# Softmax-numerator scratch buffer in the attention step of a fused attention, routing and mixture-FFN kernel with hand-placed semaphores

A Trainium2 kernel in raw Bass, reviewed for correctness before it was run.

## The reference

~~~python
import numpy as np
import jax
import jax.numpy as jnp
def _softmax(x, axis=-1):
    return jax.nn.softmax(x, axis=axis)
def _gelu(x):
    return jax.nn.gelu(x, approximate=True)
def _silu(x):
    return jax.nn.silu(x)
def _sigmoid(x):
    return jax.nn.sigmoid(x)
def _layernorm(x, axis=-1, eps=1e-05):
    m = jnp.mean(x, axis=axis, keepdims=True)
    v = jnp.var(x, axis=axis, keepdims=True)
    return (x - m) / jnp.sqrt(v + eps)
def _scatter_add(tgt, idx, src, axis=0):
    return tgt.at[idx].add(src)
def _segment_sum(src, seg, n):
    return jax.ops.segment_sum(src, seg, n)
kernel_name = 'mk_seq_postln_d1_jaxref_r4_1a6f00'
def setup_inputs(seed: int=0):
    np.random.seed(seed)
    _w = jnp.asarray
    def _L0_attn_setup():
        import jax, jax.numpy as jnp
        import numpy as np
        DIM = 256
        HEADS = 1
        HDIM = DIM // HEADS
        INNER = 16
        B, L = (2, 1024)
        ROPE_BASE = 32.0
        def _apply_rope(x, pos, base):
            d = x.shape[-1]
            inv_freq = base ** (-jnp.arange(0, d, 2, dtype=jnp.float32) / d)
            ang = pos[:, None].astype(jnp.float32) * inv_freq
            emb = jnp.concatenate([ang, ang], axis=-1)
            cos = jnp.cos(emb)[None, :, None, :].astype(x.dtype)
            sin = jnp.sin(emb)[None, :, None, :].astype(x.dtype)
            x1, x2 = (x[..., :d // 2], x[..., d // 2:])
            rot = jnp.concatenate([-x2, x1], axis=-1)
            return x * cos + rot * sin
        key = jax.random.key(seed)
        ks = jax.random.split(key, 7)
        hidden_states = jax.random.normal(ks[0], (B, L, DIM), dtype=jnp.float32)
        Wq = jax.random.normal(ks[1], (DIM, DIM), dtype=jnp.float32) * 0.02
        Wk = jax.random.normal(ks[2], (DIM, DIM), dtype=jnp.float32) * 0.02
        fc1_w = jax.random.normal(ks[3], (INNER, 1), dtype=jnp.float32) * 0.1
        fc1_b = jax.random.normal(ks[4], (INNER,), dtype=jnp.float32) * 0.1
        fc2_w = jax.random.normal(ks[5], (DIM, INNER), dtype=jnp.float32) * 0.1
        fc2_b = jax.random.normal(ks[6], (DIM,), dtype=jnp.float32) * 0.1
        return {'hidden_states': hidden_states, 'Wq': Wq, 'Wk': Wk, 'fc1_w': fc1_w, 'fc1_b': fc1_b, 'fc2_w': fc2_w, 'fc2_b': fc2_b}
    _L0_attn_in = _L0_attn_setup()
    def _L0_ffn_setup():
        import jax, jax.numpy as jnp
        import numpy as np
        TAU = 1.0
        K_ROUTE = 3
        EPS = 1e-08
        def _route_combine_weights(x_addr, U, k, tau):
            z = x_addr @ U.T
            topv, topi = jax.lax.top_k(z, k)
            w = jax.nn.softmax(topv / (tau + EPS), axis=1)
            N, L = z.shape
            rows = jnp.arange(N)[:, None]
            return jnp.zeros((N, L), z.dtype).at[rows, topi].add(w)
        def _mixture(inp, C, W):
            L = W.shape[0]
            y = jnp.zeros((inp.shape[0], W.shape[1]), inp.dtype)
            for e in range(L):
                y = y + C[:, e:e + 1] * (inp @ W[e].T)
            return y
        key = jax.random.key(seed)
        ks = jax.random.split(key, 8)
        B, T, D_in, H, D_out, L, d_addr = (8, 2048, 256, 256, 256, 12, 64)
        def unit_rows(k, L_, d_):
            U = jax.random.normal(k, (L_, d_), dtype=jnp.float32)
            U = U - U.mean(axis=1, keepdims=True)
            return U / (jnp.linalg.norm(U, axis=1, keepdims=True) + EPS)
        def norm_tape(k, shape):
            W = jax.random.normal(k, shape, dtype=jnp.float32)
            n = jnp.sqrt(jnp.sum(W * W, axis=tuple(range(1, W.ndim)), keepdims=True)) + 1e-12
            return W / n
        x = jax.random.normal(ks[0], (B, T, D_in), dtype=jnp.float32)
        P_w = jax.random.normal(ks[1], (d_addr, D_in), dtype=jnp.float32) / np.sqrt(D_in)
        U1 = unit_rows(ks[2], L, d_addr)
        U2 = unit_rows(ks[3], L, d_addr)
        U3 = unit_rows(ks[4], L, d_addr)
        W1 = norm_tape(ks[5], (L, H, D_in))
        W2 = norm_tape(ks[6], (L, D_out, H))
        b2 = norm_tape(ks[7], (L, D_out))
        return {'x': x, 'P_w': P_w, 'U1': U1, 'U2': U2, 'U3': U3, 'W1': W1, 'W2': W2, 'b2': b2}
    _L0_ffn_in = _L0_ffn_setup()
    _d = {'L0_attn_hidden_states': _L0_attn_in['hidden_states'], 'L0_attn_Wq': _L0_attn_in['Wq'], 'L0_attn_Wk': _L0_attn_in['Wk'], 'L0_attn_fc1_w': _L0_attn_in['fc1_w'], 'L0_attn_fc1_b': _L0_attn_in['fc1_b'], 'L0_attn_fc2_w': _L0_attn_in['fc2_w'], 'L0_attn_fc2_b': _L0_attn_in['fc2_b'], 'L0_ffn_P_w': _L0_ffn_in['P_w'], 'L0_ffn_U1': _L0_ffn_in['U1'], 'L0_ffn_U2': _L0_ffn_in['U2'], 'L0_ffn_U3': _L0_ffn_in['U3'], 'L0_ffn_W1': _L0_ffn_in['W1'], 'L0_ffn_W2': _L0_ffn_in['W2'], 'L0_ffn_b2': _L0_ffn_in['b2']}
    _x0 = _d['L0_attn_hidden_states']
    _d['L0_attn_hidden_states'] = jax.random.normal(jax.random.fold_in(jax.random.key(seed), 1), (8, 512, 256), dtype=_x0.dtype)
    del _x0
    return _d
def reference(L0_attn_hidden_states, L0_attn_Wq, L0_attn_Wk, L0_attn_fc1_w, L0_attn_fc1_b, L0_attn_fc2_w, L0_attn_fc2_b, L0_ffn_P_w, L0_ffn_U1, L0_ffn_U2, L0_ffn_U3, L0_ffn_W1, L0_ffn_W2, L0_ffn_b2):
    def _L0_attn_ref(hidden_states, Wq, Wk, fc1_w, fc1_b, fc2_w, fc2_b):
        import jax, jax.numpy as jnp
        import numpy as np
        DIM = 256
        HEADS = 1
        HDIM = DIM // HEADS
        INNER = 16
        B, L = (2, 1024)
        ROPE_BASE = 32.0
        def _apply_rope(x, pos, base):
            d = x.shape[-1]
            inv_freq = base ** (-jnp.arange(0, d, 2, dtype=jnp.float32) / d)
            ang = pos[:, None].astype(jnp.float32) * inv_freq
            emb = jnp.concatenate([ang, ang], axis=-1)
            cos = jnp.cos(emb)[None, :, None, :].astype(x.dtype)
            sin = jnp.sin(emb)[None, :, None, :].astype(x.dtype)
            x1, x2 = (x[..., :d // 2], x[..., d // 2:])
            rot = jnp.concatenate([-x2, x1], axis=-1)
            return x * cos + rot * sin
        b, l, _ = hidden_states.shape
        q = (hidden_states @ Wq.T).reshape(b, l, HEADS, HDIM).astype(jnp.bfloat16)
        k = (hidden_states @ Wk.T).reshape(b, l, HEADS, HDIM).astype(jnp.bfloat16)
        pos = jnp.arange(l)
        q = _apply_rope(q, pos, ROPE_BASE)
        k = _apply_rope(k, pos, ROPE_BASE)
        scores = jnp.einsum('bqhd,bkhd->bhqk', q.astype(jnp.float32), k.astype(jnp.float32)) / HDIM ** 0.5
        causal = jnp.tril(jnp.ones((l, l), dtype=bool))
        exp_qk = jnp.where(causal[None, None], jnp.exp(scores), 0.0)
        o = jnp.swapaxes(exp_qk.sum(axis=-1), 1, 2)
        o = jax.nn.relu(o @ fc1_w.T + fc1_b)
        return o @ fc2_w.T + fc2_b
    def _L0_ffn_ref(x, P_w, U1, U2, U3, W1, W2, b2):
        import jax, jax.numpy as jnp
        import numpy as np
        TAU = 1.0
        K_ROUTE = 3
        EPS = 1e-08
        def _route_combine_weights(x_addr, U, k, tau):
            z = x_addr @ U.T
            topv, topi = jax.lax.top_k(z, k)
            w = jax.nn.softmax(topv / (tau + EPS), axis=1)
            N, L = z.shape
            rows = jnp.arange(N)[:, None]
            return jnp.zeros((N, L), z.dtype).at[rows, topi].add(w)
        def _mixture(inp, C, W):
            L = W.shape[0]
            y = jnp.zeros((inp.shape[0], W.shape[1]), inp.dtype)
            for e in range(L):
                y = y + C[:, e:e + 1] * (inp @ W[e].T)
            return y
        B, T, D = x.shape
        xf = x.reshape(B * T, D)
        xa = xf @ P_w.T
        C1 = _route_combine_weights(xa, U1, K_ROUTE, TAU)
        C2 = _route_combine_weights(xa, U2, K_ROUTE, TAU)
        C3 = _route_combine_weights(xa, U3, K_ROUTE, TAU)
        h = jax.nn.gelu(_mixture(xf, C1, W1), approximate=False)
        y = _mixture(h, C2, W2) + C3 @ b2
        return y.reshape(B, T, -1)
    x = L0_attn_hidden_states
    x = _layernorm(x + _L0_attn_ref(x, L0_attn_Wq, L0_attn_Wk, L0_attn_fc1_w, L0_attn_fc1_b, L0_attn_fc2_w, L0_attn_fc2_b), axis=-1)
    x = _layernorm(x + _L0_ffn_ref(x, L0_ffn_P_w, L0_ffn_U1, L0_ffn_U2, L0_ffn_U3, L0_ffn_W1, L0_ffn_W2, L0_ffn_b2), axis=-1)
    return x
_drawn_inputs = setup_inputs
def setup_inputs(seed=0):
    import zlib
    import numpy as np
    out = dict(_drawn_inputs(seed))
    spreads = {}
    factors = {'L0_attn_Wq': 8.0,
     'L0_attn_Wk': 8.0,
     'L0_attn_fc1_b': 26.051,
     'L0_ffn_U1': 8.0,
     'L0_ffn_U2': 8.0,
     'L0_ffn_W1': 8.0,
     'L0_ffn_W2': 8.0,
     'L0_attn_fc2_b': 7.102}
    for name, (base, spread) in spreads.items():
        noise = np.random.default_rng([zlib.crc32(name.encode()), seed]).standard_normal(out[name].shape)
        drawn = base * np.exp(spread * noise) if base else spread * noise
        out[name] = jnp.asarray(drawn.astype(out[name].dtype))
    for name, factor in factors.items():
        out[name] = (out[name] * factor).astype(out[name].dtype)
    return out
~~~

## The kernel before

This version failed with a data race:

~~~text
RaceCondition: Single-core race (core 0)
WRITE(expd) without proper synchronization with prior op WRITE(expd) which is Activation instruction #10, but this WRITE is only synchronized with Activation instructions through #9.
Prior Instruction I-335 : ACT Activation wait:S[score_done]>=1 out=[dt.bfloat16@expd_set:[[512, 128], [1, 128]], dt.float32@o_set:[[8, 128], [4, 1]]] in=[dt.float32@bank2_set:[[512, 128], [1, 128]], 0, 0.0625, 0] func=ActivationFunctionType.Exp  update:S[exp_done]++1
Current Instruction I-337 : ACT Activation wait:S[score_done]>=2 out=[dt.bfloat16@expd_set:[[512, 128], [1, 256]], dt.float32@o_set+1:[[8, 128], [4, 1]]] in=[dt.float32@bank3_set:[[512, 128], [1, 256]], 0, 0.0625, 0] func=ActivationFunctionType.Exp  update:S[exp_done]++1
~~~

~~~python
from contextlib import ExitStack
import numpy as np
import concourse.bass as bass
from concourse import mybir
ALU = mybir.AluOpType
ACT = mybir.ActivationFunctionType
AX = mybir.AxisListType
ENGINE = mybir.EngineType
F32 = mybir.dt.float32
F16 = mybir.dt.float16
BF16 = mybir.dt.bfloat16
I32 = mybir.dt.int32
U32 = mybir.dt.uint32
P = 128
DIM = 256
NC = DIM // P
NSEQ, SEQ = 8, 512
TPS = SEQ // P
NT = NSEQ * TPS
INNER = 16
PAD = 32
NE = 12
NS = NE + 1
TOPK = 3
NR = 3
NM = 2
REC = 4
NREC = NE // TOPK
GROUPS = TPS * NM
EPS = 1e-5
MASKED = -1e30
ROPE_BASE = 32.0
C_COS, C_SIN = 0, SEQ
C_IDENT = 2 * SEQ
C_MASK = C_IDENT + P
C_TRI = C_MASK + P
C_PICK = C_TRI + GROUPS * NE
C_EVEC = C_PICK + GROUPS * NREC * REC
C_ONES = C_EVEC + 1
NCONST = C_ONES + 1
def shape_constants():
    half = DIM // 2
    inv = np.float32(ROPE_BASE) ** (-np.arange(0, DIM, 2, dtype=np.float32) / np.float32(DIM))
    ang = np.arange(SEQ, dtype=np.float32)[:, None] * inv.astype(np.float32)
    c = np.zeros((P, NCONST), np.float32)
    assert half == P
    c[:, C_COS:C_COS + SEQ] = np.cos(ang).T
    c[:, C_SIN:C_SIN + SEQ] = np.sin(ang).T
    c[:, C_IDENT:C_IDENT + P] = np.eye(P)
    q, k = np.arange(P)[:, None], np.arange(P)[None, :]
    c[:, C_MASK:C_MASK + P] = np.where(k > q, MASKED, 0.0)
    n = GROUPS * NE
    i, j = np.arange(n)[:, None], np.arange(n)[None, :]
    c[:n, C_TRI:C_TRI + n] = (i // NE == j // NE) & (i <= j)
    place = np.array([[g * TOPK + r + 1 for r in range(REC)] for g in range(NREC)]).reshape(-1)
    place[place > NE] = -1
    for g in range(GROUPS):
        c[:n, C_PICK + g * NREC * REC:C_PICK + (g + 1) * NREC * REC] = -1
        c[g * NE:(g + 1) * NE, C_PICK + g * NREC * REC:C_PICK + (g + 1) * NREC * REC] = place
    c[:n, C_EVEC] = np.arange(n) % NE + 1
    c[:, C_ONES] = 1
    return c
def build(nc, x, xT, wqkT, gate, fc2, p_w, uT, w1T, w2T, b2e, constb, constf, out):
    ctx = ExitStack()
    with ctx:
        def sb(name, shape, dt):
            return ctx.enter_context(nc.sbuf_tensor(name, shape, dt))
        def ps(name, shape, dt=F32):
            return ctx.enter_context(nc.psum_tensor(name, shape, dt))
        def sem(name):
            return ctx.enter_context(nc.semaphore(name))
        xs = sb("xs", [P, NT, DIM], F32)
        x1 = sb("x1", [P, TPS, DIM], F32)
        x1T = sb("x1T", [P, NT, 2, NC, P], F16)
        W = sb("W", [P, NM, NS, 2, NC * DIM], F16)
        xTb = sb("xTb", [P, 2, NC, SEQ], F32)
        wqk = sb("wqk", [P, NC, 4, P], F32)
        cb = sb("cb", [P, NCONST], BF16)
        identf = sb("identf", [P, P], F32)
        iota12 = sb("iota12", [P, NE], F32)
        gatew = sb("gatew", [P, 2, PAD], F32)
        fc2s = sb("fc2s", [P, DIM], F32)
        b2s = sb("b2s", [P, DIM], F32)
        pws = sb("pws", [64, NC, P], F32)
        uTs = sb("uTs", [64, NR * NE], F32)
        MT = sb("MT", [P, 2, NC, NR * NE], F16)
        MTf = sb("MTf", [P, NC, NR * NE], F32)
        qk = sb("qk", [P, 2, NC, SEQ], BF16)
        xcos = sb("xcos", [P, 2, NC, SEQ], BF16)
        xsin = sb("xsin", [P, 2, NC, SEQ], BF16)
        qkr = sb("qkr", [P, 2, NC, SEQ], BF16)
        expd = sb("expd", [P, SEQ], BF16)
        o = sb("o", [P, 2, TPS], F32)
        hg = sb("hg", [P, TPS, PAD], F32)
        hgT = sb("hgT", [P, P], F32)
        stats = sb("stats", [P, TPS, 6], F32)
        mv = sb("mv", [P, TPS, 2], F32)
        ve = sb("ve", [P, TPS], F32)
        rstd = sb("rstd", [P, TPS], F32)
        minus_half = sb("minus_half", [P, TPS], F32)
        zs = sb("zs", [P, TPS * NR, NE], F32)
        top8 = sb("top8", [P, TPS * NR, 8], F32)
        idx8 = sb("idx8", [P, TPS * NR, 8], U32)
        ez = sb("ez", [P, TPS * NR, NE], F32)
        ez2 = sb("ez2", [P, TPS * NR, NE], F32)
        picked = sb("picked", [P, 3, TPS * NR, NE], F32)
        maskf = sb("maskf", [P, TPS * NR, NE], F32)
        maskb = sb("maskb", [P, TPS, NM, NE], BF16)
        esum = sb("esum", [P, TPS, NR], F32)
        escale = sb("escale", [P, TPS, NR], F32)
        C = sb("C", [P, NT, NM, NS], F32)
        C3 = sb("C3", [P, TPS, PAD], F32)
        C3T = sb("C3T", [P, P], F32)
        used = sb("used", [GROUPS * NE, 1], F32)
        usedb = sb("usedb", [GROUPS * NE, 1], BF16)
        rank = sb("rank", [GROUPS * NE, 1], F32)
        onehot = sb("onehot", [GROUPS * NE, GROUPS * NREC * REC], BF16)
        ids = sb("ids", [1, NT, NM, NREC, REC], I32)
        wtmp = sb("wtmp", [P, 2, NC * DIM], F32)
        amax = sb("amax", [P, 3], F32)
        amaxa = sb("amaxa", [P, 3], F32)
        pow2 = sb("pow2", [P, 3], F32)
        ipow2 = sb("ipow2", [P, 3], F32)
        scale = sb("scale", [P, 3], F32)
        iscale = sb("iscale", [P, 3], F32)
        cscale = sb("cscale", [P, NR], F32)
        acc1 = sb("acc1", [P, 2, DIM], F32)
        hact = sb("hact", [P, 2, DIM], F32)
        hT = sb("hT", [P, 2, 2, NC, P], F16)
        st2 = sb("st2", [P, 2, 6], F32)
        mv2 = sb("mv2", [P, 2, 2], F32)
        ve2 = sb("ve2", [P, 2], F32)
        rstd2 = sb("rstd2", [P, 2], F32)
        bank = [ps(f"bank{i}", [P, 512]) for i in range(8)]
        PROJ, SCORE, ROW, XPOSE, MISC = (0, 1), (2, 3), (4, 5), 6, 7
        MIX1, MIX2, EXTRA, HT = (0, 1), (2, 3), (4, 5), 6
        ld_const = sem("ld_const")
        ld_seq = sem("ld_seq")
        ld_w = sem("ld_w")
        proj_done = sem("proj_done")
        qk_copied = sem("qk_copied")
        rope_done = sem("rope_done")
        score_done = sem("score_done")
        exp_done = sem("exp_done")
        hg_done = sem("hg_done")
        hgT_done = sem("hgT_done")
        hgT_copied = sem("hgT_copied")
        row_done = sem("row_done")
        row_free = sem("row_free")
        mv_done = sem("mv_done")
        rstd_done = sem("rstd_done")
        x1_done = sem("x1_done")
        x1T_done = sem("x1T_done")
        x1hi_done = sem("x1hi_done")
        x1lo_done = sem("x1lo_done")
        z_done = sem("z_done")
        z_copied = sem("z_copied")
        ez_in = sem("ez_in")
        ez_done = sem("ez_done")
        mask_done = sem("mask_done")
        count_done = sem("count_done")
        used_done = sem("used_done")
        rank_done = sem("rank_done")
        onehot_done = sem("onehot_done")
        id_done = sem("id_done")
        ids_done = sem("ids_done")
        C3_done = sem("C3_done")
        C3T_done = sem("C3T_done")
        C3T_copied = sem("C3T_copied")
        C_done = sem("C_done")
        xres_done = sem("xres_done")
        M_done = sem("M_done")
        MT_done = sem("MT_done")
        amax_done = sem("amax_done")
        amaxa_done = sem("amaxa_done")
        scale_done = sem("scale_done")
        w_split = sem("w_split")
        zero_done = sem("zero_done")
        dve_attn = sem("dve_attn")
        dve_route = sem("dve_route")
        dve_setup = sem("dve_setup")
        dve_ffn = sem("dve_ffn")
        pool_step = sem("pool_step")
        m1_done = sem("m1_done")
        m1_init = sem("m1_init")
        m1_free = sem("m1_free")
        m2_done = sem("m2_done")
        m2_free = sem("m2_free")
        ex_done = sem("ex_done")
        ex_free = sem("ex_free")
        gelu_done = sem("gelu_done")
        hT_done = sem("hT_done")
        hhi_done = sem("hhi_done")
        hlo_done = sem("hlo_done")
        mv2_done = sem("mv2_done")
        rstd2_done = sem("rstd2_done")
        y_done = sem("y_done")
        stored = sem("stored")
        held = sem("held")
        Wf = W.rearrange("p m e h n -> p (m e) (h n)").bitcast(F32)
        def const(col, n, rows=P):
            return cb[0:rows, col:col + n]
        def wait(eng, s, value):
            if not (isinstance(value, int) and value <= 0):
                eng.wait_ge(s, value)
        def hold(eng, s, value):
            eng.wait_ge(s, value)
            if not isinstance(value, int):
                eng.sem_inc(held, 1)
        def by_sequence(step):
            def run(eng):
                step(0, True, False)
                with eng.Fori(1, NSEQ) as b:
                    step(b, True, True)
                step(NSEQ, False, True)
            return run
        def by_tile(eng, step):
            step(0, 0, True, False, False)
            step(1, 1, True, True, False)
            with eng.Fori(1, NT // 2) as pair:
                step(2 * pair, 0, True, True, True)
                step(2 * pair + 1, 1, True, True, True)
            step(NT, 0, False, True, True)
            step(NT + 1, 1, False, False, True)
        def load_ids(eng, engine, t, m, g):
            _, v = nc.values_load_multi_w_load_instructions(
                ids[0:1, bass.ds(t, 1), m, bass.ds(g, 1), :].rearrange("p a b c -> p (a b c)"),
                engines=[engine], min_val=0, max_val=NE,
                skip_runtime_bounds_check_because="an id is a sum of one-hot entries times 1..12")
            return v
        block = ctx.enter_context(nc.Block())
        @block.sync
        def _(sp):
            def load_seq(b):
                wait(sp, proj_done, 4 * (b - 1) if not isinstance(b, int) or b > 1 else 0)
                parity = b % 2
                sp.dma_start(xTb[:, bass.ds(parity, 1), :, :].rearrange("p a c n -> p (a c) n"),
                             xT[bass.ds(b, 1), :, :, :].rearrange("a p c n -> p (a c) n")).then_inc(ld_seq, 16)
                sp.dma_start(xs[:, bass.ds(b * TPS, TPS), :],
                             x[bass.ds(b, 1), :, :, :].rearrange("a t p d -> p (a t) d")).then_inc(ld_seq, 16)
            load_seq(0)
            sp.dma_start(pws[:, :, :], p_w.rearrange("k (c p) -> k c p", c=NC)).then_inc(ld_const, 16)
            sp.dma_start(uTs[:, :], uT).then_inc(ld_const, 16)
            sp.dma_start(fc2s[:, :], fc2).then_inc(ld_const, 16)
            sp.dma_start(b2s[:, :], b2e).then_inc(ld_const, 16)
            sp.wait_ge(ld_seq, 32)
            load_seq(1)
            for m, w in ((0, w1T), (1, w2T)):
                sp.dma_start(Wf[:, m * NS + 1:(m + 1) * NS, :], w.rearrange("p e n -> p e n")).then_inc(ld_w, 16)
                sp.wait_ge(ld_w, 16 * (m + 1))
            with sp.Fori(2, NSEQ) as b:
                sp.wait_ge(ld_seq, 32 * b)
                load_seq(b)
            with sp.Fori(0, NT) as t:
                sp.wait_ge(y_done, t + 1)
                sp.dma_start(out[bass.ds(t, 1), :, :].rearrange("a p d -> p (a d)"),
                             xs[:, bass.ds(t, 1), :].rearrange("p a d -> p (a d)")).then_inc(stored, 16)
            sp.wait_ge(stored, 16 * NT)
        @block.gpsimd
        def _(pool):
            steps = [0]
            def link(ins):
                steps[0] += 1
                ins.then_inc(pool_step, 1)
                pool.wait_ge(pool_step, steps[0])
            pool.memset(minus_half[:, :], -0.5).then_inc(zero_done, 1)
            pool.memset(C[:, :, :, 0:1], 0.0).then_inc(zero_done, 1)
            pool.memset(C3[:, :, :], 0.0).then_inc(zero_done, 1)
            for m in range(NM):
                pool.memset(Wf[:, m * NS, :], 0.0).then_inc(zero_done, 1)
            pool.wait_ge(zero_done, 5)
            pool.wait_ge(amax_done, 3)
            pool.partition_all_reduce(amaxa[:, :], amax[:, :], P, bass.bass_isa.ReduceOp.max).then_inc(amaxa_done, 1)
            pool.wait_ge(scale_done, 1)
            pieces = [(m, e) for m in range(NM) for e in range(1, NS)]
            per = len(pieces) // NSEQ
            for s in range(NSEQ):
                pool.wait_ge(mv_done, TPS * (s + 1))
                if s:
                    pool.wait_ge(x1_done, TPS * s)
                link(pool.tensor_scalar(ve[:, :], mv[:, :, 1], EPS, 0.0, ALU.add, ALU.add))
                pool.tensor_tensor(rstd[:, :], ve[:, :], minus_half[:, :], ALU.pow).then_inc(rstd_done, 1)
                for i, (m, e) in enumerate(pieces[s * per:(s + 1) * per]):
                    tmp = wtmp[:, i % 2, :]
                    link(pool.tensor_scalar(tmp, Wf[:, m * NS + e, :], scale[:, m:m + 1], 0.0, ALU.mult, ALU.add))
                    link(pool.tensor_copy(W[:, m, e, 0, :], tmp))
                    pool.tensor_tensor(W[:, m, e, 1, :], tmp, W[:, m, e, 0, :], ALU.subtract).then_inc(w_split, 1)
            base = steps[0]
            with pool.Fori(0, NT, 2) as t:
                for p in range(2):
                    hold(pool, mv2_done, t + p + 1)
                    pool.tensor_scalar(ve2[:, p:p + 1], mv2[:, p, 1:2], EPS, 0.0, ALU.add, ALU.add)\
                        .then_inc(pool_step, 1)
                    pool.wait_ge(pool_step, t + (base + p + 1))
                    pool.tensor_tensor(rstd2[:, p:p + 1], ve2[:, p:p + 1], minus_half[:, 0:1], ALU.pow)\
                        .then_inc(rstd2_done, 1)
        @block.scalar
        def _(act):
            act.dma_start(wqk[:, :, :, :], wqkT).then_inc(ld_const, 16)
            act.dma_start(cb[:, :], constb).then_inc(ld_const, 16)
            act.dma_start(identf[:, :], constf[:, 0:P]).then_inc(ld_const, 16)
            act.dma_start(iota12[:, :], constf[:, P:P + NE]).then_inc(ld_const, 16)
            act.dma_start(gatew[:, :, :], gate).then_inc(ld_const, 16)
            def step(b, attend, route):
                s = b - 1
                if route:
                    act.wait_ge(hgT_done, s + 1)
                    act.activation(hgT[:, :], bank[MISC][:, 0:P], ACT.Copy).then_inc(hgT_copied, 1)
                if attend:
                    if not isinstance(b, int):
                        act.wait_ge(rope_done, b)
                    for g in range(4):
                        act.wait_ge(proj_done, 4 * b + (g + 1))
                        act.activation(qk[:, g // 2, g % 2, :], bank[PROJ[g % 2]][:, :], ACT.Copy)\
                            .then_inc(qk_copied, 1)
                if route:
                    for t in range(TPS):
                        act.wait_ge(x1T_done, TPS * s + (t + 1))
                        act.activation(x1T[:, bass.ds(TPS * s + t, 1), 0, :, :].rearrange("p a c n -> p (a c n)"),
                                       bank[XPOSE][:, 0:DIM], ACT.Copy).then_inc(x1hi_done, 1)
                if attend:
                    if isinstance(b, int):
                        parity = b % 2
                    else:
                        parity = b % 2
                        act.wait_ge(hg_done, b)
                    for t in range(TPS):
                        act.wait_ge(score_done, TPS * b + (t + 1))
                        n = (t + 1) * P
                        act.activation(expd[:, 0:n], bank[SCORE[t % 2]][:, 0:n], ACT.Exp, scale=float(DIM) ** -0.5,
                                       accum_out=o[:, bass.ds(parity, 1), t]).then_inc(exp_done, 1)
                if route:
                    act.wait_ge(ez_in, s + 1)
                    act.activation(ez2[:, :, :], ez[:, :, :], ACT.Exp).then_inc(ez_done, 1)
                    act.wait_ge(C3T_done, s + 1)
                    act.activation(C3T[:, :], bank[MISC][:, 0:P], ACT.Copy).then_inc(C3T_copied, 1)
            by_sequence(step)(act)
            def ffn(t, p, first, second, third):
                if second:
                    act.wait_ge(hT_done, t)
                    act.activation(hT[:, 1 - p, 0, :, :].rearrange("p c n -> p (c n)"), bank[HT][:, 0:DIM], ACT.Copy,
                                   scale=ipow2[:, 0:1]).then_inc(hhi_done, 1)
                if first:
                    v = load_ids(act, ENGINE.Activation, t, 0, 0)
                    act.wait_ge(m1_done, TOPK * t + 1)
                    b = MIX1[(TOPK * p) % 2]
                    act.activation(acc1[:, p, :], bank[b][:, 0:DIM], ACT.Copy,
                                   scale=C[:, bass.ds(t, 1), 0, bass.ds(v[0], 1)].rearrange("p a b -> p (a b)"))\
                        .then_inc(m1_init, 1)
                    act.wait_ge(m1_free, 2 * t + 4)
                    act.activation(hact[:, p, :], acc1[:, p, :], ACT.Gelu).then_inc(gelu_done, 1)
            act.wait_ge(ids_done, NSEQ)
            act.wait_ge(C_done, NSEQ)
            by_tile(act, ffn)
        @block.tensor
        def _(pe):
            pe.wait_ge(ld_const, 16 * 9)
            pe.wait_ge(ld_seq, 32)
            def step(b, attend, route):
                s = b - 1
                def project(g):
                    if g == 0:
                        pe.wait_ge(ld_seq, 32 * b + 32)
                    if not (isinstance(b, int) and g < 2):
                        pe.wait_ge(qk_copied, 4 * b + (g - 1))
                    for c in range(NC):
                        mm = pe.matmul(bank[PROJ[g % 2]][:, :], wqk[:, c, g, :],
                                       xTb[:, bass.ds(b % 2, 1), c, :].rearrange("p a n -> p (a n)"),
                                       start=(c == 0), stop=(c == NC - 1))
                    mm.then_inc(proj_done, 1)
                def rows(n, lhsT, rhs, t):
                    pe.wait_ge(row_free, n + 1)
                    lo, hi = PAD * t, PAD * (t + 1)
                    pe.matmul(bank[ROW[t % 2]][:, 0:DIM], lhsT[lo:hi, :], rhs[lo:hi, :],
                              start=True, stop=True).then_inc(row_done, 1)
                if route:
                    pe.wait_ge(hg_done, s + 1)
                    pe.wait_ge(C3T_copied, s + 1)
                    pe.transpose(bank[MISC][:, 0:P], hg[:, :, :].rearrange("p t n -> p (t n)"), identf[:, :])\
                        .then_inc(hgT_done, 1)
                if attend:
                    project(0)
                if route:
                    pe.wait_ge(hgT_copied, s + 1)
                    for t in (0, 1):
                        rows(2 * TPS * s + t, hgT, fc2s, t)
                if attend:
                    project(1)
                if route:
                    for t in (2, 3):
                        rows(2 * TPS * s + t, hgT, fc2s, t)
                if attend:
                    project(2)
                    project(3)
                if route:
                    for t in range(TPS):
                        pe.wait_ge(x1_done, TPS * s + (t + 1))
                        pe.wait_ge(x1lo_done, TPS * s + (t + 1))
                        for c in range(NC):
                            tr = pe.transpose(bank[XPOSE][:, c * P:(c + 1) * P],
                                              x1[:, t, c * P:(c + 1) * P], identf[:, :])
                        tr.then_inc(x1T_done, 1)
                if attend:
                    pe.wait_ge(rope_done, b + 1)
                    for t in range(TPS):
                        if not (isinstance(b, int) and t < 2):
                            pe.wait_ge(exp_done, TPS * b + (t - 1))
                        n = (t + 1) * P
                        sc = bank[SCORE[t % 2]]
                        for c in range(NC):
                            pe.matmul(sc[:, 0:n], qkr[:, 0, c, t * P:(t + 1) * P], qkr[:, 1, c, 0:n],
                                      start=(c == 0), stop=False, skip_group_check=True)
                        pe.matmul(sc[:, t * P:n], const(C_IDENT, P), const(C_MASK, P),
                                  start=False, stop=True, skip_group_check=True).then_inc(score_done, 1)
                if route:
                    pe.wait_ge(MT_done, 1)
                    pe.wait_ge(x1lo_done, TPS * s + (TPS + 1))
                    for t in range(TPS):
                        zr = bank[MISC][:, 128 + t * NR * NE:128 + (t + 1) * NR * NE]
                        k = 0
                        for c in range(NC):
                            for hx, hm in ((0, 0), (0, 1), (1, 0)):
                                mm = pe.matmul(zr, x1T[:, bass.ds(TPS * s + t, 1), hx, c, :].rearrange("p a n -> p (a n)"),
                                               MT[:, hm, c, :], start=(k == 0), stop=(k == 5))
                                k += 1
                    mm.then_inc(z_done, 1)
                    n = GROUPS * NE
                    pe.wait_ge(mask_done, s + 1)
                    pe.matmul(bank[MISC][0:n, 0:1], maskb[:, :, :, :].rearrange("p t m e -> p (t m e)"),
                              const(C_ONES, 1), start=True, stop=True).then_inc(count_done, 1)
                    pe.wait_ge(used_done, s + 1)
                    pe.matmul(bank[MISC][0:n, 0:1], const(C_TRI, n, n), usedb[:, :], start=True, stop=True)\
                        .then_inc(rank_done, 1)
                    pe.wait_ge(onehot_done, s + 1)
                    pe.matmul(bank[MISC][0:1, 0:P], const(C_EVEC, 1, n), onehot[:, :], start=True, stop=True)\
                        .then_inc(id_done, 1)
                    pe.wait_ge(ids_done, s + 1)
                    pe.wait_ge(C3_done, s + 1)
                    pe.transpose(bank[MISC][:, 0:P], C3[:, :, :].rearrange("p t n -> p (t n)"), identf[:, :])\
                        .then_inc(C3T_done, 1)
                    pe.wait_ge(C3T_copied, s + 2)
                    for t in range(TPS):
                        rows(2 * TPS * s + (TPS + t), C3T, b2s, t)
            for c in range(NC):
                mm = pe.matmul(bank[MISC][:, c * NR * NE:(c + 1) * NR * NE], pws[:, c, :], uTs[:, :],
                               start=True, stop=True)
            mm.then_inc(M_done, 1)
            by_sequence(step)(pe)
            extras = pe.alloc_register("pe_extras")
            pe.reg_mov(extras, 0)
            def slot(where, lhs, m, e, s):
                k = 0
                for c in range(NC):
                    for hx, hw in ((0, 0), (0, 1), (1, 0)):
                        mm = pe.matmul(where[:, 0:DIM], lhs(hx, c),
                                       W[:, m, bass.ds(e, 1), hw, c * DIM:(c + 1) * DIM].rearrange("p a n -> p (a n)"),
                                       start=(k == 0), stop=(k == 5))
                        k += 1
                mm.then_inc(s, 1)
            def further(flag, lhs, m, t):
                with pe.If(flag != 0):
                    with pe.Fori(1, NREC) as g:
                        v = load_ids(pe, ENGINE.PE, t, m, g)
                        with pe.If(v[0] != 0):
                            n = pe.snap(extras, min_val=0, max_val=2 * NT * NE)
                            for j in range(TOPK):
                                if j != 1:
                                    pe.wait_ge(ex_free, n + (j // 2 + 1))
                                slot(bank[EXTRA[j % 2]], lhs, m, v[j], ex_done)
                            pe.reg_add(extras, extras, TOPK)
                        with pe.Else():
                            pe.nop()
                        pe.nop()
                with pe.Else():
                    pe.nop()
                pe.nop()
            def ffn(t, p, first, second, third):
                if third:
                    u = t - 2
                    v = load_ids(pe, ENGINE.PE, u, 1, 0)
                    pe.wait_ge(hlo_done, u + 2)
                    for j in range(TOPK):
                        if j == 2:
                            further(v[3], lambda hx, c: hT[:, p, hx, c, :], 1, u)
                        pe.wait_ge(m2_free, TOPK * u + (j + 1))
                        slot(bank[MIX2[(TOPK * p + j) % 2]], lambda hx, c: hT[:, p, hx, c, :], 1, v[j], m2_done)
                if second:
                    pe.wait_ge(gelu_done, t)
                    pe.wait_ge(hlo_done, t)
                    for c in range(NC):
                        tr = pe.transpose(bank[HT][:, c * P:(c + 1) * P], hact[:, 1 - p, c * P:(c + 1) * P], identf[:, :])
                    tr.then_inc(hT_done, 1)
                if first:
                    def lhs(hx, c):
                        return x1T[:, bass.ds(t, 1), hx, c, :].rearrange("p a n -> p (a n)")
                    v = load_ids(pe, ENGINE.PE, t, 0, 0)
                    for j in range(TOPK):
                        if j < 2:
                            pe.wait_ge(m1_free, 2 * t + (j + 1))
                        else:
                            further(v[3], lhs, 0, t)
                            pe.wait_ge(m1_init, t + 1)
                        slot(bank[MIX1[(TOPK * p + j) % 2]], lhs, 0, v[j], m1_done)
            pe.wait_ge(w_split, NM * NE)
            pe.wait_ge(row_free, 2 * TPS * NSEQ + 2)
            by_tile(pe, ffn)
        @block.vector
        def _(dve):
            def chain(s, per):
                count = [0, 0]
                def start(base):
                    count[0], count[1] = base, 0
                def link(ins, alone=False):
                    count[1] += 1
                    ins.then_inc(s, 1)
                    (hold if alone else wait)(*((dve, s, count[0] + count[1])))
                def end():
                    assert count[1] == per, count[1]
                return start, link, end
            setup_start, setup, _ = chain(dve_setup, 0)
            setup_start(0)
            attn_start, attn, attn_end = chain(dve_attn, 2)
            route_start, route, route_end = chain(dve_route, 18)
            def rope(b):
                attn_start(2 * b)
                dve.wait_ge(qk_copied, 4 * b + 4)
                if not isinstance(b, int):
                    dve.wait_ge(score_done, TPS * b)
                cos = const(C_COS, SEQ).unsqueeze(1).to_broadcast([P, 4, SEQ])
                sin = const(C_SIN, SEQ).unsqueeze(1).to_broadcast([P, 4, SEQ])
                flat = [a[:, :, :, :].rearrange("p a c n -> p (a c) n") for a in (qk, xcos, xsin)]
                attn(dve.tensor_tensor(flat[1], flat[0], cos, ALU.mult))
                attn(dve.tensor_tensor(flat[2], flat[0], sin, ALU.mult))
                dve.tensor_tensor(qkr[:, :, 0, :], xcos[:, :, 0, :], xsin[:, :, 1, :], ALU.subtract)
                dve.tensor_tensor(qkr[:, :, 1, :], xcos[:, :, 1, :], xsin[:, :, 0, :], ALU.add).then_inc(rope_done, 1)
                attn_end()
            def step(b, attend, do_route):
                s = b - 1
                if do_route:
                    route_start(18 * s)
                    dve.wait_ge(exp_done, TPS * b)
                    sums = o[:, bass.ds((b + 1) % 2, 1), :].rearrange("p a t -> p (a t)")\
                        .unsqueeze(2).to_broadcast([P, TPS, PAD])
                    w, bias = (gatew[:, i, :].unsqueeze(1).to_broadcast([P, TPS, PAD]) for i in (0, 1))
                    route(dve.tensor_tensor(hg[:, :, :], sums, w, ALU.mult))
                    route(dve.tensor_tensor(hg[:, :, :], hg[:, :, :], bias, ALU.add))
                    dve.tensor_scalar(hg[:, :, :], hg[:, :, :], 0.0, None, ALU.max).then_inc(hg_done, 1)
                    for t in range(TPS):
                        xt = xs[:, bass.ds(TPS * s + t, 1), :].rearrange("p a d -> p (a d)")
                        dve.wait_ge(row_done, 2 * TPS * s + (t + 1))
                        dve.tensor_tensor(xt, bank[ROW[t % 2]][:, 0:DIM], xt, ALU.add).then_inc(row_free, 1)
                        hold(dve, row_free, 2 * TPS * s + (t + 3))
                        route(dve.bn_stats(stats[:, t, :], xt), alone=True)
                        dve.bn_aggr(mv[:, t, :], stats[:, t, :]).then_inc(mv_done, 1)
                if attend:
                    rope(b)
                if do_route:
                    dve.wait_ge(mv_done, TPS * s + TPS)
                    dve.wait_ge(rstd_done, s + 1)
                    for t in range(TPS):
                        xt = xs[:, bass.ds(TPS * s + t, 1), :].rearrange("p a d -> p (a d)")
                        dve.tensor_scalar(x1[:, t, :], xt, mv[:, t, 0:1], rstd[:, t:t + 1], ALU.subtract, ALU.mult)\
                            .then_inc(x1_done, 1)
                    for t in range(TPS):
                        dve.wait_ge(x1hi_done, TPS * s + (t + 1))
                        tile = x1T[:, bass.ds(TPS * s + t, 1), :, :, :]
                        dve.tensor_tensor(tile[:, :, 1, :, :].rearrange("p a c n -> p (a c n)"), bank[XPOSE][:, 0:DIM],
                                          tile[:, :, 0, :, :].rearrange("p a c n -> p (a c n)"), ALU.subtract)\
                            .then_inc(x1lo_done, 1)
                    n = TPS * NR
                    dve.wait_ge(z_done, s + 1)
                    dve.tensor_scalar(zs[:, :, :].rearrange("p g e -> p (g e)"), bank[MISC][:, 128:128 + n * NE],
                                      iscale[:, 2:3], None, ALU.mult).then_inc(z_copied, 1)
                    hold(dve, z_copied, s + 1)
                    for g in range(n):
                        mx = dve.max(top8[:, g, :], zs[:, g, :])
                    route(mx, alone=True)
                    for g in range(n):
                        mi = dve.max_index(idx8[:, g, :], top8[:, g, :], zs[:, g, :])
                    route(mi)
                    dve.tensor_tensor(ez[:, :, :], zs[:, :, :], top8[:, :, 0:1].to_broadcast([P, n, NE]), ALU.subtract)\
                        .then_inc(ez_in, 1)
                    lanes = iota12[:, :].unsqueeze(1).to_broadcast([P, n, NE])
                    for j in range(TOPK):
                        pick = dve.tensor_tensor(picked[:, j, :, :], lanes, idx8[:, :, j:j + 1].to_broadcast([P, n, NE]),
                                                 ALU.is_equal)
                    route(pick)
                    route(dve.tensor_tensor(maskf[:, :, :], picked[:, 0, :, :], picked[:, 1, :, :], ALU.add))
                    route(dve.tensor_tensor(maskf[:, :, :], maskf[:, :, :], picked[:, 2, :, :], ALU.add))
                    dve.tensor_copy(maskb[:, :, :, :], maskf[:, :, :].rearrange("p (t r) e -> p t r e", t=TPS)[:, :, 0:NM, :])\
                        .then_inc(mask_done, 1)
                    m = GROUPS * NE
                    dve.wait_ge(count_done, s + 1)
                    route(dve.tensor_scalar(used[:, :], bank[MISC][0:m, 0:1], 1.0, None, ALU.min))
                    dve.tensor_copy(usedb[:, :], used[:, :]).then_inc(used_done, 1)
                    dve.wait_ge(rank_done, s + 1)
                    route(dve.tensor_tensor(rank[:, :], bank[MISC][0:m, 0:1], used[:, :], ALU.mult))
                    dve.tensor_scalar(onehot[:, :], const(C_PICK, GROUPS * NREC * REC, m), rank[:, 0:1], None,
                                      ALU.is_equal).then_inc(onehot_done, 1)
                    dve.wait_ge(ez_done, s + 1)
                    route(dve.tensor_tensor(ez2[:, :, :], ez2[:, :, :], maskf[:, :, :], ALU.mult))
                    route(dve.tensor_reduce(esum[:, :, :].rearrange("p t r -> p (t r)"), ez2[:, :, :], AX.X, ALU.add))
                    route(dve.reciprocal(esum[:, :, :], esum[:, :, :]))
                    route(dve.tensor_tensor(escale[:, :, :], esum[:, :, :],
                                            cscale[:, :].unsqueeze(1).to_broadcast([P, TPS, NR]), ALU.mult))
                    route(dve.tensor_tensor(ez[:, :, :], ez2[:, :, :],
                                            escale[:, :, :].rearrange("p t r -> p (t r)").unsqueeze(2)
                                            .to_broadcast([P, n, NE]), ALU.mult))
                    weights = ez[:, :, :].rearrange("p (t r) e -> p t r e", t=TPS)
                    dve.tensor_copy(C3[:, :, 1:NS], weights[:, :, NM, :]).then_inc(C3_done, 1)
                    dve.wait_ge(id_done, s + 1)
                    dve.tensor_copy(ids[0:1, bass.ds(TPS * s, TPS), :, :, :].rearrange("p t m g r -> p (t m g r)"),
                                    bank[MISC][0:1, 0:P]).then_inc(ids_done, 1)
                    dve.tensor_copy(C[:, bass.ds(TPS * s, TPS), :, 1:NS], weights[:, :, 0:NM, :]).then_inc(C_done, 1)
                    for t in range(TPS):
                        xt = xs[:, bass.ds(TPS * s + t, 1), :].rearrange("p a d -> p (a d)")
                        dve.wait_ge(row_done, 2 * TPS * s + (TPS + t + 1))
                        dve.tensor_tensor(xt, bank[ROW[t % 2]][:, 0:DIM], x1[:, t, :], ALU.add).then_inc(row_free, 1)
                    route_end()
            dve.sem_inc(row_free, 2)
            dve.sem_inc(m1_free, 2)
            dve.sem_inc(m2_free, 2)
            dve.sem_inc(ex_free, 1)
            dve.sem_inc(x1lo_done, 1)
            dve.sem_inc(hlo_done, 1)
            dve.sem_inc(C3T_copied, 1)
            dve.wait_ge(ld_const, 16 * 9)
            step(0, True, False)
            dve.wait_ge(M_done, 1)
            setup(dve.tensor_copy(MTf[:, :, :].rearrange("p c n -> p (c n)"), bank[MISC][:, 0:NC * NR * NE]))
            dve.tensor_reduce(amax[:, 2:3], MTf[:, :, :], AX.XY, ALU.max, apply_absolute_value=True).then_inc(amax_done, 1)
            for m in range(NM):
                dve.wait_ge(ld_w, 16 * (m + 1))
                dve.tensor_reduce(amax[:, m:m + 1], Wf[:, m * NS + 1:(m + 1) * NS, :], AX.XY, ALU.max,
                                  apply_absolute_value=True).then_inc(amax_done, 1)
            dve.wait_ge(amaxa_done, 1)
            setup(dve.tensor_scalar(amaxa[:, :], amaxa[:, :], 1e-30, None, ALU.max))
            setup(dve.tensor_scalar(pow2[:, :].bitcast(U32), amaxa[:, :].bitcast(U32), 0x7F800000, None,
                                    ALU.bitwise_and))
            setup(dve.reciprocal(ipow2[:, :], pow2[:, :]))
            setup(dve.tensor_scalar(scale[:, :], ipow2[:, :], 256.0, None, ALU.mult))
            setup(dve.tensor_scalar(iscale[:, :], pow2[:, :], 1.0 / 256.0, None, ALU.mult))
            setup(dve.memset(cscale[:, :], 1.0))
            setup(dve.tensor_copy(cscale[:, 0:1], iscale[:, 0:1]))
            setup(dve.tensor_tensor(cscale[:, 1:2], iscale[:, 1:2], pow2[:, 0:1], ALU.mult))
            dve.sem_inc(scale_done, 1)
            setup(dve.tensor_scalar(MTf[:, :, :], MTf[:, :, :], scale[:, 2:3], None, ALU.mult))
            setup(dve.tensor_copy(MT[:, 0, :, :], MTf[:, :, :]))
            dve.tensor_tensor(MT[:, 1, :, :], MTf[:, :, :], MT[:, 0, :, :], ALU.subtract).then_inc(MT_done, 1)
            dve.wait_ge(zero_done, 5)
            with dve.Fori(1, NSEQ) as b:
                step(b, True, True)
            step(NSEQ, False, True)
            extras = dve.alloc_register("dve_extras")
            dve.reg_mov(extras, 0)
            def weight(t, m, e):
                return C[:, bass.ds(t, 1), m, bass.ds(e, 1)].rearrange("p a b -> p (a b)")
            def add_slot(sums, where, t, m, e, s):
                dve.scalar_tensor_tensor(sums, where[:, 0:DIM], weight(t, m, e), sums, ALU.mult, ALU.add).then_inc(s, 1)
            def further(flag, sums, t, m):
                with dve.If(flag != 0):
                    with dve.Fori(1, NREC) as g:
                        v = load_ids(dve, ENGINE.DVE, t, m, g)
                        with dve.If(v[0] != 0):
                            n = dve.snap(extras, min_val=0, max_val=2 * NT * NE)
                            for j in range(TOPK):
                                dve.wait_ge(ex_done, n + (j + 1))
                                dve.wait_ge(ex_free, n + (j + 1))
                                add_slot(sums, bank[EXTRA[j % 2]], t, m, v[j], ex_free)
                            dve.reg_add(extras, extras, TOPK)
                        with dve.Else():
                            dve.nop()
                        dve.nop()
                with dve.Else():
                    dve.nop()
                n = dve.snap(extras, min_val=0, max_val=2 * NT * NE)
                hold(dve, ex_free, n + 1)
            def finish(t, p):
                xt = xs[:, bass.ds(t, 1), :].rearrange("p a d -> p (a d)")
                dve.wait_ge(rstd2_done, t + 1)
                dve.wait_ge(mv2_done, t + 1)
                dve.tensor_scalar(xt, xt, mv2[:, p, 0:1], rstd2[:, p:p + 1], ALU.subtract, ALU.mult).then_inc(y_done, 1)
            def ffn(t, p, first, second, third):
                if third:
                    u = t - 2
                    v = load_ids(dve, ENGINE.DVE, u, 1, 0)
                    sums = xs[:, bass.ds(u, 1), :].rearrange("p a d -> p (a d)")
                    for j in range(TOPK):
                        if j:
                            hold(dve, m2_free, TOPK * u + (j + 2))
                        if j == 2:
                            further(v[3], sums, u, 1)
                        dve.wait_ge(m2_done, TOPK * u + (j + 1))
                        add_slot(sums, bank[MIX2[(TOPK * p + j) % 2]], u, 1, v[j], m2_free)
                    hold(dve, m2_free, TOPK * u + 5)
                    dve.bn_stats(st2[:, p, :], sums).then_inc(dve_ffn, 1)
                    hold(dve, dve_ffn, u + 1)
                    dve.bn_aggr(mv2[:, p, :], st2[:, p, :]).then_inc(mv2_done, 1)
                if second:
                    dve.wait_ge(hhi_done, t)
                    dve.scalar_tensor_tensor(hT[:, 1 - p, 1, :, :].rearrange("p c n -> p (c n)"), bank[HT][:, 0:DIM],
                                             ipow2[:, 0:1], hT[:, 1 - p, 0, :, :].rearrange("p c n -> p (c n)"),
                                             ALU.mult, ALU.subtract).then_inc(hlo_done, 1)
                if first:
                    v = load_ids(dve, ENGINE.DVE, t, 0, 0)
                    sums = acc1[:, p, :]
                    dve.wait_ge(m1_init, t + 1)
                    for j in (1, 2):
                        dve.wait_ge(m1_done, TOPK * t + (j + 1))
                        if j == 2:
                            hold(dve, m1_free, 2 * t + 3)
                            further(v[3], sums, t, 0)
                        add_slot(sums, bank[MIX1[(TOPK * p + j) % 2]], t, 0, v[j], m1_free)
                if third:
                    finish(t - 2, p)
            dve.wait_ge(C_done, NSEQ)
            dve.wait_ge(row_free, 2 * TPS * NSEQ + 2)
            by_tile(dve, ffn)
_OUT = (NSEQ, SEQ, DIM)
def kernel(**inputs):
    import ml_dtypes
    import concourse.bacc as _bacc
    from concourse import mybir as _mybir
    from concourse.bass_utils import run_bass_kernel_spmd as _run
    a = {k: np.asarray(v) for k, v in inputs.items()}
    x = a["L0_attn_hidden_states"]
    gate = np.zeros((2, PAD), np.float32)
    gate[0, :INNER] = a["L0_attn_fc1_w"][:, 0]
    gate[1, :INNER] = a["L0_attn_fc1_b"]
    gate[1, INNER] = 1
    fc2 = np.zeros((P // PAD, PAD, DIM), np.float32)
    fc2[:, :INNER] = a["L0_attn_fc2_w"].T
    fc2[:, INNER] = a["L0_attn_fc2_b"]
    b2e = np.zeros((P // PAD, PAD, DIM), np.float32)
    b2e[:, 1:NS] = a["L0_ffn_b2"]
    wqk = np.concatenate([a["L0_attn_Wq"], a["L0_attn_Wk"]]).T.reshape(NC, P, 4, P).transpose(1, 0, 2, 3)
    def experts(w):
        return w.transpose(2, 0, 1).reshape(NC, P, NE, DIM).transpose(1, 2, 0, 3).reshape(P, NE, NC * DIM)
    consts = np.zeros((P, P + NE), np.float32)
    consts[:, :P] = np.eye(P)
    consts[:, P:] = np.arange(NE)
    arrays = {
        "x": x.reshape(NSEQ, TPS, P, DIM),
        "xT": x.reshape(NSEQ, SEQ, NC, P).transpose(0, 3, 2, 1),
        "wqkT": wqk,
        "gate": np.broadcast_to(gate, (P, 2, PAD)),
        "fc2": fc2.reshape(P, DIM),
        "p_w": a["L0_ffn_P_w"],
        "uT": np.concatenate([a["L0_ffn_U1"], a["L0_ffn_U2"], a["L0_ffn_U3"]]).T,
        "w1T": experts(a["L0_ffn_W1"]),
        "w2T": experts(a["L0_ffn_W2"]),
        "b2e": b2e.reshape(P, DIM),
        "constb": shape_constants().astype(ml_dtypes.bfloat16),
        "constf": consts,
    }
    arrays = {"in_" + k: np.ascontiguousarray(v) for k, v in arrays.items()}
    nc = _bacc.Bacc("TRN2", target_bir_lowering=False, num_devices=1)
    args = [nc.dram_tensor(k, v.shape, _mybir.dt.from_np(v.dtype), kind="ExternalInput").ap() for k, v in arrays.items()]
    out = nc.dram_tensor("out", (NT, P, DIM), F32, kind="ExternalOutput").ap()
    build(nc, *args, out)
    r = _run(nc, [arrays], core_ids=[0])
    return r.results[0]["out"].reshape(_OUT)
~~~

## The change

The kernel runs causal exp-sum attention, a layer norm, top-3 routing over 12 experts and a two-layer expert mixture for eight sequences, with every engine ordered by explicit semaphores. The elementwise exp output `expd` is only a scratch target, since the row sums leave through `accum_out`. This revision gives `expd` two slots, chosen by `t % 2`. Each exp then writes a slot whose previous writer is already known to be finished through the existing `score_done`/`exp_done` handshake.

~~~diff
--- before.py
+++ after.py
@@ -88,9 +88,9 @@
         qk = sb("qk", [P, 2, NC, SEQ], BF16)
         xcos = sb("xcos", [P, 2, NC, SEQ], BF16)
         xsin = sb("xsin", [P, 2, NC, SEQ], BF16)
         qkr = sb("qkr", [P, 2, NC, SEQ], BF16)
-        expd = sb("expd", [P, SEQ], BF16)
+        expd = sb("expd", [P, 2, SEQ], BF16)
         o = sb("o", [P, 2, TPS], F32)
         hg = sb("hg", [P, TPS, PAD], F32)
         hgT = sb("hgT", [P, P], F32)
         stats = sb("stats", [P, TPS, 6], F32)
@@ -326,9 +326,9 @@
                         act.wait_ge(hg_done, b)
                     for t in range(TPS):
                         act.wait_ge(score_done, TPS * b + (t + 1))
                         n = (t + 1) * P
-                        act.activation(expd[:, 0:n], bank[SCORE[t % 2]][:, 0:n], ACT.Exp, scale=float(DIM) ** -0.5,
+                        act.activation(expd[:, t % 2, 0:n], bank[SCORE[t % 2]][:, 0:n], ACT.Exp, scale=float(DIM) ** -0.5,
                                        accum_out=o[:, bass.ds(parity, 1), t]).then_inc(exp_done, 1)
                 if route:
                     act.wait_ge(ez_in, s + 1)
                     act.activation(ez2[:, :, :], ez[:, :, :], ACT.Exp).then_inc(ez_done, 1)
~~~

## The check

The check is the build for the chip, then a run in the instruction-level simulator with its race detector on. The run must end, and the outputs must be finite and agree with the reference within bounds. The ways it can end:

A. it passes
B. a data race: two accesses to the same memory (SBUF, PSUM or DRAM) that nothing orders, a PSUM bank conflict among them
C. a semaphore race: a wait that different increments can meet, or an increment or clear that is not ordered with a wait and can change what the wait sees
D. deadlock or hang: instructions wait on each other for ever, whether the build finds the cycle, the simulator stops, or the run times out
E. NaN or inf turns up in an output or on the way
F. wrong values: finite, but they differ from the reference by more than the check allows
G. a read of memory that was never written or still holds another tile's data, or an access out of bounds
H. the build refuses the kernel: no space, an operand or instruction that the hardware rules do not allow, or a check of the builder such as low-precision accumulation
I. the chip stops the program with an error

## The review, before the run

**The changed buffer.** ScalarE is the only writer of `expd`, and nothing reads it.
- Exp `t=2` reuses slot 0 after `score_done >= 4b+3`. The tensor engine produced that score after `pe.wait_ge(exp_done, TPS * b + (t - 1))`, so exp `t=0` is complete. Exp `t=3` against `t=1` is the same with 2.
- Across sequences, `act.wait_ge(hg_done, b)` follows the Vector wait `exp_done >= TPS*b`, so all four earlier exps are finished.
- The `o` columns are disjoint, and the `o` parity is protected by the same `hg_done`.
- The extra 1 KiB per partition brings SBUF to about 187 KB, which fits. The reported race is closed.

**Attention and routing, checked safe.**
- `xTb`: the load of `b` waits `proj_done >= 4(b-1)`.
- PROJ banks: `qk_copied >= 4b+g-1`. `qk`: `rope_done >= b`. `qkr` and `xcos`: `score_done >= 4b`.
- ROW banks: row n waits `row_free >= n+1`, with two initial credits. The total is 66, as waited before the FFN.
- XPOSE: `x1lo_done` starts at 1 and alternates with `x1T_done` and `x1hi_done`.
- MISC: each write follows the previous reader (`C3T_copied`, `hgT_copied`, `mask_done`, `used_done`, `onehot_done`, `ids_done`).
- `route` is called 18 times and `attn` twice, matching their bases. The VectorE skill page says same-engine read-after-write needs a semaphore; each dependent pair here has a `route`, a `hold` or a round trip through another engine.
- Pool: `wtmp`, `ve` and `rstd` reuse is covered by `link` and `x1_done`.
- Padding in `hg`, `C3`, `C` and W slot 0 is initialised.

**FFN second layer, checked safe.** Vector calls `further(v[3], sums, u, 1)` before `dve.wait_ge(m2_done, TOPK * u + (j + 1))`. The tensor engine likewise runs `further` before slot 2, so the orders agree.

**FFN first layer, the place that deserves the least trust.** At `j == 2` the tensor engine runs `further(v[3], lhs, 0, t)` and only afterwards issues the slot that raises `m1_done` to 3t+3. Vector executes `dve.wait_ge(m1_done, TOPK * t + (j + 1))`, which is 3t+3, before its own `further`.

Take the first tile with `v[3] != 0`, with n = 0:
- Tensor: `ex_free >= 1` is met by the initial credit. Extra slots 0 and 1 go to the two EXTRA banks, and `ex_done` = 2. Extra slot 2 needs `ex_free >= n + 2 = 2`.
- Vector: the only code that raises `ex_free` again is `add_slot` inside `further`. Vector is still waiting for `m1_done >= 3t+3`.
- The tensor engine cannot issue that slot until `further` returns.

Neither engine can move. ScalarE then waits on `m1_free >= 2t+4`, and Pool and SP wait behind it. Two EXTRA banks cannot absorb the three slots of a record, and every nonzero record runs all three.

**Does `v[3]` become nonzero?** It is the fourth distinct expert in a 128-token tile. Score standard deviation is about 16·2.56²/16 ≈ 6.5, so late tokens have a huge `o`. Their normalised rows are nearly parallel, and they share three experts. The first token of each sequence has `o = exp(s)` with s centred near 0. Often `o` is small there, and its row is mostly random `x` plus bias, so it chooses other experts. Over eight sequences, at least one first tile with four or more experts in U1 is close to certain.

**Numerics.** Hi/lo fp16 splits and power-of-two scales (`cscale`, `ipow2`) cancel consistently, and masked scores give exp 0. A remaining doubt is a missed ordering in the sequence loop, which comes before the FFN.

A 5%, B 11%, C 2%, D 75%, E 1%, F 3%, G 1%, H 1%, I 1%

Forecast: D.

## The result

The version deadlocked.

~~~text
DeadlockException: Deadlock detected!
simulate(): machine quiescent with 7 timeline(s) still parked — deadlock:
  core 0 I-302: parked on SemWait { wait: SyncWait { sync_type: semaphore, id: 158, ant_name: Some("mv2_done"), wait_mode: sem_ge_reg, wait_value: None, wait_reg: Some("Pool_tmp_299") }, receive_overhead_ns: 8 }
  core 0 I-3549: parked on SemWait { wait: SyncWait { sync_type: semaphore, id: 147, ant_name: Some("m1_done"), wait_mode: sem_ge_imm, wait_value: Some(3), wait_reg: None }, receive_overhead_ns: 11 }
  core 0 I-4588: parked on SemWait { wait: SyncWait { sync_type: semaphore, id: 160, ant_name: Some("y_done"), wait_mode: sem_ge_reg, wait_value: None, wait_reg: Some("SP_tmp_107") }, receive_overhead_ns: 0 }
  core 0 I-4651: parked on SemWait { wait: SyncWait { sync_type: semaphore, id: 153, ant_name: Some("ex_free"), wait_mode: sem_ge_reg, wait_value: None, wait_reg: Some("PE_tmp_1126") }, receive_overhead_ns: 12 }
  core 0 I-485: parked on SemWait { wait: SyncWait { sync_type: semaphore, id: 149, ant_name: Some("m1_free"), wait_mode: sem_ge_imm, wait_value: Some(4), wait_reg: None }, receive_overhead_ns: 8 }
  core 0 I-487: parked on DeviceAcquire { device: Engine { engine: Activation, component: WAIT_STAGE }, role: OTHER, parts: DeviceParts { mask: 65535, mode: 0 } }
  core 0 I-492: parked on DeviceAcquire { device: Engine { engine: Activation, component: WAIT_STAGE }, role: OTHER, parts: DeviceParts { mask: 65535, mode: 0 } }
  Core 0: DVE waits for PE, PE waits for DVE.
  The program has branches, so an instruction said to be still to come may never run.
  Core 0: DVE is stuck at I-3549 (EventSemaphore, just after kernel.py:659): m1_done (Sem147) is 2 and must be >= 3. PE I-1200 (Matmult, kernel.py:455) would add 1, but comes 26 instructions after I-4651, where PE is stuck; 9 more instructions would add to it.
  Core 0: PE is stuck at I-4651 (FusedRegOps, just before kernel.py:455): ex_free (Sem153) is 1 and must be >= 2. DVE I-3580 (TensorScalarPtr, kernel.py:659) would add 1, but comes 10 instructions after I-3549, where DVE is stuck; 23 more instructions would add to it.
  Core 0: PL is stuck at I-302 (EventSemaphore, just before kernel.py:292): mv2_done (Sem158) is 0 and must be >= 1. DVE I-3902 (BNStatsAggregate, kernel.py:698) would add 1, but comes 115 instructions after I-3549, where DVE is stuck; 3 more instructions would add to it.
[cut]
~~~

## The repair

A later version passed the same check. Against the failing version:

~~~diff
--- before.py
+++ after.py
@@ -706,10 +706,10 @@
                     sums = acc1[:, p, :]
                     dve.wait_ge(m1_init, t + 1)
                     for j in (1, 2):
-                        dve.wait_ge(m1_done, TOPK * t + (j + 1))
                         if j == 2:
                             hold(dve, m1_free, 2 * t + 3)
                             further(v[3], sums, t, 0)
+                        dve.wait_ge(m1_done, TOPK * t + (j + 1))
                         add_slot(sums, bank[MIX1[(TOPK * p + j) % 2]], t, 0, v[j], m1_free)
                 if third:
                     finish(t - 2, p)
~~~

## Which parts matter

Each of these was run through the same check:

- only the part of the repair at lines 713 to 713 (from `add_slot(sums, bank[MIX1[(TOPK * p + j) % 2]], t, 0, v[j], m1_free)`) of the failing version: deadlocked, as before

## Why

The fault lies in the first expert layer, at `j == 2`. The tensor engine and Vector do the same two things there in opposite order. The changed `expd` lines play no part.

**Tensor engine, code order, first layer.** It issues slots `j` = 0 and 1, each raising `m1_done`. At `j == 2` it runs `further(v[3], lhs, 0, t)`, then `pe.wait_ge(m1_init, t + 1)`, and only then issues the slot that makes `m1_done` 3t+3.

**Vector, code order, first layer.** For `j` = 2 it executes `dve.wait_ge(m1_done, TOPK * t + (j + 1))` first. After that come `hold(dve, m1_free, 2 * t + 3)` and `further(v[3], sums, t, 0)`.

**The tile.** Vector is parked on `m1_done` with the immediate 3. That is 3t+3 with t = 0, so this is the first tile. `m1_done` is 2, the two slots already issued.

**Inside the tensor engine's `further`.** It waits before extra slots `j` = 0 and `j` = 2, for n+1 and n+2. It is parked needing `ex_free >= 2`. Since `extras` grows by `TOPK`, n is a multiple of 3, so this is `j` = 2 with n = 0.
- Slot 0 passed on the credit from `dve.sem_inc(ex_free, 1)`.
- Slot 1 has no wait.
- Slot 2 reuses `EXTRA[0]` and needs Vector to have consumed slot 0.

**The cycle.** The next `ex_free` increment is Vector's `add_slot` inside its own `further`, which follows the `m1_done >= 3` wait. The next `m1_done` increment is the tensor engine's third main slot, which follows its `further`. The tool puts these 10 and 26 instructions past the two stuck points.

**The others follow.**
- ScalarE waits `m1_free >= 4`. `m1_free` starts at 2, and Vector's `j` = 1 add makes it 3.
- Pool waits on `mv2_done` and SP on `y_done`, both raised only by later Vector work.

**Why it depends on data.** The cycle needs `v[3] != 0`, meaning a fourth expert in the tile. The tensor engine being inside the extra-slot loop shows that this held on tile 0.

**The repair.** It moves the `m1_done` wait below the `if j == 2` block, just before `add_slot`. Vector now enters `further` without needing the third main slot. It consumes extra slot 0 and `ex_free` becomes 2, so the tensor engine can issue extra slot 2; as Vector consumes the extra slots of any later records, the tensor engine finishes `further` and then issues the slot Vector waits for. Both engines have the same order, as the second layer already had.

**Which half matters.** Adding the wait before `add_slot` while keeping the earlier one still deadlocked. The removal of the early wait is therefore a needed part of this repair. The added line keeps the read of the MIX1 bank behind the matmul. Without it, `add_slot` would have only `m1_init` and its earlier waits in front of it, so a race is likely (removal alone: not run). For `j` = 1 the move changes nothing, because no `further` stands between. The two lines cure the fault: they change the order itself and keep every wait.

**What is not settled.** The version before stopped on the `expd` race. The first-layer lines are untouched by the change, so the cycle was already there, but no run shows that version going past its race.

## On a chip

Yes: each engine runs its own in-order stream of waits, so the same two waits would block each other on a chip at the first tile whose first-layer routing uses a fourth expert, and the run would end in a timeout. This rests on the code, on the architecture page (engines synchronise only through semaphores) and on the hang-debugging page, which lists unsatisfiable semaphore waits as a cause; no chip run is shown.

## The review in hindsight

The review was right in letter, place and cause. The deciding step was to set the two engines' code orders side by side at `j == 2`: "Vector executes `dve.wait_ge(m1_done, TOPK * t + (j + 1))`, which is 3t+3, before its own `further`." It had just found the matching order in the second layer, which made the difference visible.

It then counted credits: one initial `ex_free`, two EXTRA banks, three slots. From these it predicted the exact stuck values, `ex_free >= 2` with n = 0 and `m1_done >= 3t+3`. The secondary waits on `m1_free`, Pool and SP also matched.

One link was an estimate. Whether any tile has `v[3] != 0` was argued from score statistics and called close to certain. The run confirmed it on the very first tile. Reading the code alone could not settle it, and the review was right to treat it as a separate question.

## What to carry to other kernels

When two engines share a conditional side path with its own small buffer pool, write both code orders next to each other and check that each enters the path at the same point among its other waits. Count the credits of the pool against the slots of one trip: a path that issues three slots into two banks needs its consumer inside the path before it can leave. A repaired race may only uncover the next fault, so read the later phases too. Adding a wait in the right place does not help while the early one stays, as the partial run showed.
